# A change to a kernel

A Trainium2 kernel in Tile. Each change is traced through the code before it is run; then its result is given, and at the end why.

## The reference

~~~python
import numpy as np
import jax
import jax.numpy as jnp
def _softmax(x, axis=-1):
    return jax.nn.softmax(x, axis=axis)
def _gelu(x):
    return jax.nn.gelu(x, approximate=True)
def _silu(x):
    return jax.nn.silu(x)
def _sigmoid(x):
    return jax.nn.sigmoid(x)
def _layernorm(x, axis=-1, eps=1e-5):
    m = jnp.mean(x, axis=axis, keepdims=True)
    v = jnp.var(x, axis=axis, keepdims=True)
    return (x - m) / jnp.sqrt(v + eps)
def _scatter_add(tgt, idx, src, axis=0):
    return tgt.at[idx].add(src)
def _segment_sum(src, seg, n):
    return jax.ops.segment_sum(src, seg, n)
kernel_name = 'mk_adj_resnorm_d2_adj_256_a046ff'
def setup_inputs(seed: int = 0):
    np.random.seed(seed)
    _w = jnp.asarray
    def _rec_inputs():
        import jax
        import jax.numpy as jnp
        _gk = jax.random.key(seed)
        x = -0.0003929 + 0.9999 * jax.random.normal(jax.random.fold_in(_gk, 1), (16, 1024, 256), jnp.float32)
        _w = (1.0 + jnp.arange(1024, dtype=jnp.float32)) ** -0.5
        _w = _w / _w.mean()
        _pij = jnp.clip(0.03125 * _w[:, None] * _w[None, :], 0.0, 1.0)
        _a = jax.random.uniform(jax.random.fold_in(_gk, 2), (1024, 1024)) < _pij
        _a = jnp.logical_or(_a, jnp.swapaxes(_a, -1, -2))
        _a = jnp.logical_or(_a, jnp.eye(1024, dtype=bool))
        _af = _a.astype(jnp.float32)
        _af = _af * jax.random.uniform(jax.random.fold_in(_gk, 3), (1024, 1024), jnp.float32, 0.05, 1)
        adj = _af
        return x, adj
    x, adj = _rec_inputs()
    def _L0_gnn_setup():
        import jax, jax.numpy as jnp
        import numpy as np
        EPS = 1e-05
        def _batchnorm(x, gamma, beta):
            mu = jnp.mean(x, axis=0)
            var = jnp.var(x, axis=0)
            return (x - mu) * jax.lax.rsqrt(var + EPS) * gamma + beta
        key = jax.random.key(seed)
        ks = jax.random.split(key, 4)
        b, n, d, h, o = (32, 2048, 256, 512, 256)
        features = jax.random.normal(ks[0], (b, n, d), dtype=jnp.float32)
        A = jax.random.uniform(ks[1], (n, n), dtype=jnp.float32)
        lim1 = float(np.sqrt(6.0 / (d + h)))
        W1 = jax.random.uniform(ks[2], (h, d), minval=-lim1, maxval=lim1, dtype=jnp.float32)
        b1 = jnp.zeros((h,), jnp.float32)
        lim2 = float(np.sqrt(6.0 / (h + o)))
        W2 = jax.random.uniform(ks[3], (o, h), minval=-lim2, maxval=lim2, dtype=jnp.float32)
        b2 = jnp.zeros((o,), jnp.float32)
        g1 = jnp.ones((h,), jnp.float32)
        be1 = jnp.zeros((h,), jnp.float32)
        g2 = jnp.ones((o,), jnp.float32)
        be2 = jnp.zeros((o,), jnp.float32)
        return {'features': features, 'A': A, 'W1': W1, 'b1': b1, 'g1': g1, 'be1': be1, 'W2': W2, 'b2': b2, 'g2': g2, 'be2': be2}
    _L0_gnn_all = _L0_gnn_setup()
    _L0_gnn_in = {k: v for k, v in _L0_gnn_all.items() if k in ('W1', 'b1', 'g1', 'be1', 'W2', 'b2', 'g2', 'be2', )}
    del _L0_gnn_all
    def _L1_gnn_setup():
        import jax, jax.numpy as jnp
        import numpy as np
        HEADS = 4
        key = jax.random.key(seed)
        k1, k2, k3 = jax.random.split(key, 3)
        B, N, C = (16, 1024, 256)
        x = jax.random.normal(k1, (B, N, C), dtype=jnp.float32)
        para = jnp.ones((1, C, 32, 32), dtype=jnp.float32)
        adj = jax.random.normal(k2, (N, N), dtype=jnp.float32)
        kv_w = jax.random.normal(k3, (C, 2 * C), dtype=jnp.float32) * 0.02
        return {'x': x, 'para': para, 'adj': adj, 'kv_w': kv_w}
    _L1_gnn_all = _L1_gnn_setup()
    _L1_gnn_in = {k: v for k, v in _L1_gnn_all.items() if k in ('para', 'kv_w', )}
    del _L1_gnn_all
    return {
        "x": x,
        "adj": adj,
        "L0_gnn_W1": _L0_gnn_in["W1"],
        "L0_gnn_b1": _L0_gnn_in["b1"],
        "L0_gnn_g1": _L0_gnn_in["g1"],
        "L0_gnn_be1": _L0_gnn_in["be1"],
        "L0_gnn_W2": _L0_gnn_in["W2"],
        "L0_gnn_b2": _L0_gnn_in["b2"],
        "L0_gnn_g2": _L0_gnn_in["g2"],
        "L0_gnn_be2": _L0_gnn_in["be2"],
        "L1_gnn_para": _L1_gnn_in["para"],
        "L1_gnn_kv_w": _L1_gnn_in["kv_w"],
    }
def reference(x, adj, L0_gnn_W1, L0_gnn_b1, L0_gnn_g1, L0_gnn_be1, L0_gnn_W2, L0_gnn_b2, L0_gnn_g2, L0_gnn_be2, L1_gnn_para, L1_gnn_kv_w):
    import jax
    import jax.numpy as jnp
    def _L0_gnn_ref(features, A, W1, b1, g1, be1, W2, b2, g2, be2):
        import jax, jax.numpy as jnp
        import numpy as np
        EPS = 1e-05
        def _batchnorm(x, gamma, beta):
            mu = jnp.mean(x, axis=0)
            var = jnp.var(x, axis=0)
            return (x - mu) * jax.lax.rsqrt(var + EPS) * gamma + beta
        b, n, d = features.shape
        A_norm = A + jnp.eye(n, dtype=A.dtype)
        deg = jnp.sum(A_norm, axis=0) + jnp.sum(A_norm, axis=1) - jnp.diagonal(A_norm)
        dinv = jax.lax.rsqrt(deg)
        A_hat = A_norm * dinv[:, None] * dinv[None, :]
        agg = jnp.einsum('nm,bmd->bnd', A_hat, features)
        x = agg.reshape(-1, d)
        h = jax.nn.relu(_batchnorm(x @ W1.T + b1, g1, be1))
        out = h @ W2.T + b2
        out = _batchnorm(out, g2, be2)
        return out.reshape(b, n, -1)
    def _L1_gnn_ref(x, para, adj, kv_w):
        import jax, jax.numpy as jnp
        import numpy as np
        HEADS = 4
        B, N, C = x.shape
        h = HEADS
        hd = C // h
        fea = jnp.transpose(x, (0, 2, 1))
        c_adj = jnp.mean(fea, axis=1)
        diff = c_adj[:, None, :] - c_adj[:, :, None]
        A = jnp.abs(jnp.abs(jax.nn.sigmoid(diff) - 0.5) - 0.5) * 2.0
        A_s = (A + jnp.transpose(A, (0, 2, 1))) * 0.5
        Wg = adj[None, :, :] * A_s
        g = jnp.einsum('bcn,bnm->bcm', fea, Wg)
        g = jax.nn.relu(g * para.reshape(1, C, N))
        q = jnp.transpose(g, (0, 2, 1)).reshape(B, N, h, hd).transpose(0, 2, 1, 3)
        kv = (x @ kv_w).reshape(B, N, 2, h, hd).transpose(2, 0, 3, 1, 4)
        k, v = (kv[0], kv[1])
        scale = (1.0 + 1e-06) / (np.sqrt(hd) + 1e-06)
        attn = jax.nn.softmax(jnp.einsum('bhnd,bhmd->bhnm', q, k) * scale, axis=-1)
        out = jnp.einsum('bhnm,bhmd->bhnd', attn, v)
        return out.transpose(0, 2, 1, 3).reshape(B, N, C)
    x = _layernorm(x + _L0_gnn_ref(x, adj, L0_gnn_W1, L0_gnn_b1, L0_gnn_g1, L0_gnn_be1, L0_gnn_W2, L0_gnn_b2, L0_gnn_g2, L0_gnn_be2), axis=-1)
    x = _layernorm(x + _L1_gnn_ref(x, L1_gnn_para, adj, L1_gnn_kv_w), axis=-1)
    return x
~~~

## The kernel

This version passes the check below. Parts that the changes do not touch are left out, as marked.

~~~python
from contextlib import ExitStack
import concourse.bass as bass
import concourse.tile as tile
from concourse import mybir
from concourse.bass import ts
from concourse.masks import make_identity
from concourse._compat import with_exitstack
F32 = mybir.dt.float32
AF = mybir.ActivationFunctionType
OP = mybir.AluOpType
AX = mybir.AxisListType
PSUM = bass.MemoryType.PSUM
DRAM = bass.MemoryType.DRAM
P = 128
# ... lines 15 to 33 left out
):
    nc = tc.nc
    B, N, C = x.shape
    H = W1.shape[0]
    NT = N // P
    CT = C // P
    HT = H // P
    FB = 512
    NH = N // FB
    HD = C // HEADS
    scale = (1.0 + 1e-6) / (HD**0.5 + 1e-6)
    const = ctx.enter_context(tc.tile_pool(name="const", bufs=1))
    dram = ctx.enter_context(tc.tile_pool(name="dram", bufs=1, space=DRAM))
# ... lines 47 to 59 left out
    def load_vec(src, n, name):
        t = const.tile([P, n], F32, name=name)
        with nc.allow_non_contiguous_dma(reason="a few hundred numbers"):
# ... lines 63 to 71 left out
    o_dram = {(b, h): dram.tile([NT // NH, CD, P], F32, name=f"o{b}_{h}") for b in range(B) for h in range(NH)}
    x1_dram = {
        (b, j): dram.tile([CT, 2 * P, P], F32, name=f"x1_{b}_{j}") for b in range(2, B) for j in range(NT // 2)
# ... lines 75 to 81 left out
    def seven(product, u, v, out, done=lambda i, j: None):
        nc.scalar.copy(u, product(1))
        yield
        nc.vector.tensor_add(out[0][0], product(2), u)
        done(0, 0)
        yield
        nc.vector.tensor_add(u, product(6), u)
        yield
        nc.vector.tensor_add(v, product(7), u)
        yield
        nc.vector.tensor_add(out[1][0], product(4), v)
        done(1, 0)
        yield
        p = product(5)
# ... lines 96 to 99 left out
        nc.vector.tensor_add(out[0][1], product(3), u)
        done(0, 1)
        yield
    with ExitStack() as l0:
# ... lines 104 to 107 left out
        st1 = w0.tile([P, HT, B * NH, 6], F32, name="st1")
        units = [(b, h) for b in range(B) for h in range(NH)]
# ... lines 110 to 112 left out
        st2 = w0.tile([P, CT, B * NH, 6], F32, name="st2")
# ... lines 114 to 129 left out
        with ExitStack() as ph1:
# ... lines 131 to 134 left out
            ps = ph1.enter_context(tc.tile_pool(name="ps1", bufs=4, space=PSUM))
            adj_r = adj.rearrange("(c p) m -> p c m", p=P)
            A = []
            for i in range(0, NT, 2):
                t = hp.tile([P, 2, N], F32, tag="h", name=f"A{i}")
# ... lines 140 to 155 left out
            AhT = ahp.tile([P, NT, N], F32, name="AhT")
            KB = FB // P
            row = w0.tile([P, NT], F32, name="row")
            col = w0.tile([P, NH, NT], F32, name="col")
            diag = w0.tile([P, NT], F32, name="diag")
            scr = w0.tile([P, P], F32, name="scr")
            junk = aggp.tile([P, CT, N], F32, tag="agg", name="junk")
            for h in range(NH):
                rows = range(h * KB, (h + 1) * KB)
                for i in rows:
# ... lines 166 to 174 left out
                for j in range(NT):
                    p = ps.tile([P, FB], F32, tag="ah"[j % 2], name="pat")
                    for k, i in enumerate(rows):
# ... lines 178 to 197 left out
            for c in range(HT):
# ... lines 199 to 201 left out
                nc.scalar.copy(W1T[:, :, ts(c, P)], p[:, :C].rearrange("p (k f) -> p k f", k=CT))
            for c in range(CT):
# ... lines 204 to 206 left out
                nc.scalar.copy(W2T[:, :, ts(c, P)], p.rearrange("p (k f) -> p k f", k=HT))
            scale_half(0)
            scale_half(1)
            KN = NT // 2
            bq = [[AhT[:, i * KN : (i + 1) * KN, ts(h, FB)] for h in range(NH)] for i in range(2)]
            T = ahp.tile([P, 3, KN, FB], F32, name="T")
            t3, t2_, t4 = (T[:, i] for i in range(3))
            sx = {}
# ... lines 215 to 219 left out
            def blocks_x(b):
                return [[xts[b][:, i * KN : (i + 1) * KN, ts(c, P)] for i in range(2)] for c in range(CT)]
            def sums_x(b):
                if b < B:
                    (x00, x01), (x10, x11) = blocks_x(b)
                    t = xp.tile([P, 3, KN, P], F32, tag="s", name=f"sx{b}")
                    nc.gpsimd.tensor_sub(t[:, 0], x00, x10)
                    nc.gpsimd.tensor_add(x10, x10, x11)
                    nc.gpsimd.tensor_sub(t[:, 1], x10, x00)
                    nc.gpsimd.tensor_sub(t[:, 2], x01, t[:, 1])
                    sx[b] = t
            def aggregate(b):
                g = aggp.tile([P, CT, N], F32, tag="agg", name=f"agg{b}")
                aggT.append(g)
                out_q = [[g[:, c, ts(h, FB)] for h in range(NH)] for c in range(CT)]
                if b == 0:
                    for h in range(NH):
                        for c in range(CT):
# ... lines 238 to 246 left out
                            nc.scalar.copy(out_q[c][h], p)
                            yield
                    sums_b()
                else:
                    (x00, x01), (s1_, x11) = blocks_x(b)
                    s3, s2_, s4 = (sx[b][:, i] for i in range(3))
                    xs = {1: x00, 2: x01, 3: s4, 4: x11, 5: s1_, 6: s2_, 7: s3}
                    bs = {1: bq[0][0], 2: bq[1][0], 3: bq[1][1], 4: t4, 5: bq[0][1], 6: t2_, 7: t3}
                    def product(n):
                        p = ps.tile([P, FB], F32, tag="a", name="pa")
                        for k in range(KN):
                            nc.tensor.matmul(p, xs[n][:, k, :], bs[n][:, k, :], start=(k == 0), stop=(k == KN - 1))
                        return p
                    u, v = (tmp.tile([P, FB], F32, tag=n, name=f"{n}{b}") for n in "uv")
                    yield from seven(product, u, v, out_q)
# ... lines 262 to 265 left out
            def sums_w():
                nc.gpsimd.tensor_add(SW[:, 0], wq[1][0], wq[1][1])
                nc.gpsimd.tensor_sub(SW[:, 1], SW[:, 0], wq[0][0])
                nc.gpsimd.tensor_sub(SW[:, 2], wq[0][0], wq[1][0])
                nc.gpsimd.tensor_sub(SW[:, 3], wq[0][1], SW[:, 1])
            def hidden_blocks(b):
                (b00, b01), (b10, b11) = ([aggT[b][:, c, ts(h, FB)] for h in range(NH)] for c in range(CT))
                ws = {1: wq[0][0], 2: wq[0][1], 3: SW[:, 3], 4: wq[1][1], 5: SW[:, 0], 6: SW[:, 1], 7: SW[:, 2]}
                bs = {1: b00, 2: b10, 3: b11, 4: b10, 5: b01, 6: b00, 7: b01}
                unit = [b * NH + h for h in range(NH)]
                for u in unit:
                    hT[u] = hp.tile([P, HT, FB], F32, tag="h", name=f"hT{u}")
                nc.gpsimd.tensor_sub(b01, b11, b01)
                def half(f):
                    def product(n):
                        p = ps.tile([P, FB], F32, tag="h", name="ph")
                        nc.tensor.matmul(p, ws[n][:, ts(f, P)], bs[n], start=True, stop=True)
                        return p
                    def done(i, h):
                        nc.vector.bn_stats(st1[:, i * (HT // 2) + f, unit[h], :], out_q[i][h])
                    out_q = [[hT[unit[h]][:, i * (HT // 2) + f, :] for h in range(NH)] for i in range(2)]
                    u, v = (tmp.tile([P, FB], F32, tag=f"{n}{f}", name=f"{n}{f}_{b}") for n in "uv")
                    return seven(product, u, v, out_q, done)
                halves = [half(f) for f in range(HT // 2)]
                for k in range(7):
                    for g in halves:
                        next(g)
                    if k == 0:
                        nc.gpsimd.tensor_add(b00, b00, b01)
                    if k == 1:
                        nc.gpsimd.tensor_sub(b10, b10, b00)
                    if k == 3:
                        nc.gpsimd.tensor_sub(b01, b11, b00)
# ... lines 299 to 314 left out
            sums_x(1)
            sums_w()
            for b in range(B):
                other = hidden_blocks(b - 1) if b > 0 else iter(())
                for k, _ in enumerate(aggregate(b)):
                    next(other, None)
                    if b > 0 and k == 3:
                        sums_x(b + 1)
                for _ in other:
                    pass
            for f in range(HT):
                for h in range(NH):
                    u = (B - 1) * NH + h
# ... lines 328 to 330 left out
                    nc.scalar.copy(hT[u][:, f, :], p)
# ... lines 332 to 342 left out
        para_sb = keep.tile([P, CT, N], F32, name="para_sb")
# ... lines 344 to 346 left out
        def load_adj():
            n = len(adjs)
            if n < B * NT:
                t = adjp.tile([P, N], F32, tag="adj", name=f"adj{n}")
                nc.sync.dma_start(t, adj[ts(n % NT, P), :])
                adjs.append(t)
        def load_weights(k):
# ... lines 354 to 357 left out
            if k == NT // 2 + 1:
                nc.sync.dma_start(para_sb, para.rearrange("o (c p) h w -> p c (o h w)", p=P))
        def load(b, j):
            shape = [P, CT, 2 * P] if b == 0 else [P, 2, C]
            yts[b, j] = ldp.tile(shape, F32, tag="yt", name=f"yt{b}_{j}")
            xrs[b, j] = ldp.tile([P, 2, C], F32, tag="xr", name=f"xr{b}_{j}")
# ... lines 364 to 377 left out
        with ExitStack() as ph2:
            yp = ph2.enter_context(tc.tile_pool(name="yp", bufs=3))
            tmp = ph2.enter_context(tc.tile_pool(name="tmp2", bufs=2))
            ps = ph2.enter_context(tc.tile_pool(name="ps2", bufs=8, space=PSUM, reuse_waits="tile"))
# ... lines 382 to 389 left out
            KB_ = KEEP // NH
# ... lines 391 to 394 left out
            def first(u, fs=range(HT)):
                for f in fs:
                    nc.scalar.activation(
                        hT[u][:, f, :], hT[u][:, f, :], AF.Relu, bias=t1[:, f : f + 1], scale=s1[:, f : f + 1]
                    )
            mom = {}
            def second(b, lead, final):
                unit = [b * NH + h for h in range(NH)]
                (b00, b01), (b10, b11) = ([hT[u][:, i * KF : (i + 1) * KF, :] for u in unit] for i in range(2))
                bs = {1: b00, 2: b10, 3: b11, 4: b10, 5: b01, 6: b00, 7: b01}
                nc.vector.tensor_sub(b01, b11, b01)
                ys = [yp.tile([P, CT, FB], F32, tag="y", bufs=4, name=f"y{u}") for u in unit]
                def product(n):
                    p = ps.tile([P, FB], F32, tag="a", name="po")
                    for k in range(KF):
                        nc.tensor.matmul(p, ws[n][:, k, :], bs[n][:, k, :], start=(k == 0), stop=(k == KF - 1))
                    return p
                def done(c, h):
                    nc.vector.bn_stats(st2[:, c, b * NH + h, :], ys[h][:, c, :])
# ... lines 414 to 418 left out
                u, v = (tmp.tile([P, FB], F32, tag=n, name=f"{n}2_{b}") for n in "uv")
                out_q = [[ys[h][:, c, :] for h in range(NH)] for c in range(CT)]
                for k, _ in enumerate(seven(product, u, v, out_q, done)):
                    if k == 0:
                        (nc.vector if lead else nc.gpsimd).tensor_add(b00, b00, b01)
                    if k == 1:
                        nc.gpsimd.tensor_sub(b10, b10, b00)
                    if k == 3:
                        nc.gpsimd.tensor_sub(b01, b11, b00)
# ... lines 428 to 437 left out
            for fs in (range(KF), range(KF, HT)):
                for h in range(NH):
                    for b in pairs[0]:
                        first(b * NH + h, fs)
            for k, pair in enumerate(pairs):
                ahead = [b * NH + h for b in pairs[k + 1] for h in range(NH)] if k + 1 < len(pairs) else []
# ... lines 444 to 446 left out
                if not ahead:
                    for j in range(LDP):
                        load(0, j)
                    for j in range(LDP, NT // 2):
                        t = accp.tile([P, 2, FB], F32, tag="acc", name=f"first{j}")
# ... lines 452 to 455 left out
                for n in range(7):
                    for g in gens:
                        next(g)
                    if 2 <= n and ahead:
                        first(ahead.pop(0))
    NP = HEADS // 2
    den_lo, den_hi = 1e-20, 1e30
    def ln_stats(sm, r, name):
        n = r.shape[1]
        mv = sm.tile([P, n, 2], F32, tag="mv", name=f"mv_{name}")
        for a in range(n):
            st = sm.tile([P, 6], F32, tag="st", bufs=2, name=f"st_{name}_{a}")
            nc.vector.bn_stats(st, r[:, a, :])
            nc.vector.bn_aggr(mv[:, a, :], st)
        rs = sm.tile([P, n], F32, tag="rs", name=f"rs_{name}")
        rsqrt(rs, mv[:, :, 1], EPS)
        return mv, rs
    def ln_apply(r, mv, rs):
        nc.vector.tensor_scalar(r, r, mv[:, 0, 0:1], rs, op0=OP.subtract, op1=OP.mult)
    def fast():
      with ExitStack() as fx:
        pool = lambda name, bufs, **k: fx.enter_context(tc.tile_pool(name=name, bufs=bufs, **k))
# ... lines 478 to 486 stand in the diff
        sm = pool("sm", 10)
        rp = pool("rp", 4)
        ps_s = pool("ps_s", 2, space=PSUM)
        ps_t = pool("ps_t", 4, space=PSUM)
        x1s, x1Ts, css, crows, mvs, wgs = {}, {}, {}, {}, {}, {}
        kTs, qTs, vs, S, E, ACC, O, OT, DT = {}, {}, {}, {}, {}, {}, {}, {}, {}
        pg, hcs = {}, {}
        def bn2(b, j):
            for c in range(CT):
                t = yts[b, j][:, c, :]
                nc.scalar.activation(t, t, AF.Identity, bias=t2[:, c : c + 1], scale=s2[:, c : c + 1])
        def constants_q():
            with nc.allow_non_contiguous_dma(reason="a few hundred numbers"):
                for k, t in enumerate((s2, t2)):
                    nc.sync.dma_start(st2_dram[k].rearrange("(k p) -> p k", p=P), t)
                for q in range(NQ):
                    nc.sync.dma_start(
                        stq[q * Q : (q + 1) * Q], st2_dram.rearrange("s (d e) -> e s d", e=Q)
                    )
        def bn2_q(b, j):
            y = yts[b, j].rearrange("p a (d n) -> p a d n", n=Q)
            for k, op in enumerate((OP.mult, OP.add)):
                sc = stq[:, k, :].unsqueeze(1).unsqueeze(3).to_broadcast([P, 2, C // Q, Q])
                nc.gpsimd.tensor_tensor(y, y, sc, op)
        def rows(b, j):
# ... lines 512 to 519 stand in the diff
                p = ps_t.tile([P, 2, C], F32, tag="t", name="py")
                for a in range(2):
                    for c in range(CT):
                        nc.tensor.transpose(p[:, a, ts(c, P)], yts[b, j][:, c, ts(a, P)], ident)
                x1s[b, j] = x1p.tile([P, 2, C], F32, tag="x1", name=f"x1_{b}_{j}")
                nc.vector.tensor_add(x1s[b, j], p, xrs[b, j])
            mv, rs = ln_stats(sm, x1s[b, j], f"a{b}_{j}")
            nm = sm.tile([P, 2], F32, tag="nm", name=f"nm_a{b}_{j}")
            for a in range(2):
                nc.gpsimd.tensor_scalar(
                    nm[:, a : a + 1], mv[:, a, 0:1], rs[:, a : a + 1], -1.0, op0=OP.mult, op1=OP.mult
                )
            mvs[b, j] = nm, rs
        def ln1_b(b, j):
            nm, rs = mvs.pop((b, j))
            for a in range(2):
                r = x1s[b, j][:, a, :]
                i = 2 * j + a
                nc.scalar.activation(
                    r, r, AF.Identity, bias=nm[:, a : a + 1], scale=rs[:, a : a + 1], accum_out=css[b][:, i : i + 1]
                )
        XB = {}
        def put_x1(b, j):
            for c in range(CT):
                nc.sync.dma_start(
                    x1_dram[b, j][c].rearrange("(a p) f -> p a f", p=P), x1s[b, j][:, :, ts(c, P)]
                )
        def get_x1(b, j):
            t = XB[b, j] = ldp.tile([P, CT * 2 * P], F32, tag="yt", name=f"xb{b}_{j}")
            blk = x1_dram[b, j].rearrange("c (m n) (q f) -> q n (c m) f", n=Q, q=NQ)
            for q in range(NQ):
                nc.sync.dma_start(
# ... lines 552 to 557 stand in the diff
            for a in range(2):
                for c in range(CT):
                    nc.tensor.transpose(p[:, c, ts(a, P)], x1s[b, j][:, a, ts(c, P)], ident)
            nc.vector.tensor_copy(x1Ts[b][:, :, ts(j, 2 * P)], p)
        def means(b):
            nc.vector.tensor_scalar_mul(css[b], css[b], 1.0 / C)
            hcs[b] = sm.tile([P, NT], F32, tag="hcs", bufs=2, name=f"hcs_{b}")
            nc.vector.tensor_scalar_mul(hcs[b], css[b], 0.5)
        def crow(b):
            crows[b] = crp.tile([P, N], F32, tag="crow", name=f"crow_{b}")
            if b == 0:
                for h in range(NH):
                    p = ps_t.tile([P, FB], F32, tag="t", name="pc")
                    for k in range(FB // P):
                        j = h * (FB // P) + k
                        nc.tensor.transpose(p[:, ts(k, P)], css[b][:, j : j + 1].to_broadcast([P, P]), ident)
                    nc.scalar.copy(crows[b][:, ts(h, FB)], p)
                return
            p = ps_t.tile([P, FB], F32, tag="t", name="pc")
            nc.tensor.transpose(p[:NT, :P], css[b], ident)
            t = crows[b][:NT, :P]
            nc.scalar.copy(t, p[:NT, :P])
            nc.sync.dma_start(c_dram[b], t)
# ... lines 581 to 595 stand in the diff
            nc.vector.scalar_tensor_tensor(t, t, 1.0, adjs[b * NT + i], op0=OP.add, op1=OP.mult)
            load_adj()
        def gate(b, i):
            wg_a(b, i)
            for k in range(i - 2, i + 1) if i == NT - 1 else (i - 2,):
                if k >= 0:
                    wg_b(b, k)
        def keys(b, c, h):
            if h == 0:
                kTs[b, c] = kp.tile([P, N], F32, tag="kT", name=f"kT_{b}_{c}")
            p = ps_t.tile([P, FB], F32, tag="t", name="pk")
            for k in range(CT):
                nc.tensor.matmul(
                    p, kvw[:, k, ts(c, P)], x1Ts[b][:, k, ts(h, FB)], start=(k == 0), stop=(k == CT - 1)
                )
            (nc.vector.tensor_copy if b == 0 else nc.scalar.copy)(kTs[b, c][:, ts(h, FB)], p)
# ... lines 612 to 618 stand in the diff
                        p[:, ts(a, C)],
                        x1Ts[b][:, k, ts(j + a, P)],
                        kvw[:, k, C:],
                        start=(k == 0),
# ... lines 623 to 639 stand in the diff
            b, s = divmod(g, NS)
            hf, pair, cp = s // (NP * NT // 2), s // (NT // 2) % NP, s % (NT // 2)
            return b, hf, pair, cp
        def scores(g):
            b, hf, pair, cp = step(g)
            for a in range(2):
                cb = 2 * cp + a
                t = ps_s.tile([P, 2, FB], F32, tag="s", name=f"s{g}_{a}")
                for r in range(2):
                    for h in range(2):
                        nc.tensor.matmul(
                            t[r * HD : (r + 1) * HD, h, :],
                            kTs[b, pair][h * HD : (h + 1) * HD, ts(2 * cb + r, HD)],
                            qTs[b, pair, hf][h * HD : (h + 1) * HD, :],
# ... lines 654 to 657 left out
        def exps(g):
            for a in range(2):
                E[g, a] = ep.tile([P, 2, FB], F32, tag="e", name=f"e{g}_{a}")
# ... lines 661 to 669 left out
        def by_pe(b, hf):
            return b == B - 1 and hf == NH - 1
        def attend(g):
            b, hf, pair, cp = step(g)
            if cp == 0:
                O[b, hf, pair] = [ps_t.tile([P, FB], F32, tag="t", name=f"o{g}_{r}") for r in range(2)]
# ... lines 676 to 687 left out
            if cp == NT // 2 - 1:
                t = otp.tile([P, FB], F32, tag=f"ot{pair}", bufs=1, name=f"ot{g}")
                o = O.pop((b, hf, pair))
                nc.scalar.copy(t, o[0])
# ... lines 692 to 700 left out
        def dens(b, hf):
            p = ps_t.tile([P, FB], F32, tag="t", name="pd")
# ... lines 703 to 707 left out
            DT[b, hf] = otp.tile([P, FB], F32, tag="dt", bufs=1, name=f"dt{b}_{hf}")
            nc.scalar.copy(DT[b, hf], p)
# ... lines 710 to 713 left out
        KB = FB // P
        def recips(b, hf):
            p = ps_t.tile([P, KB, P], F32, tag="t", name="pr")
# ... lines 717 to 723 left out
        def back(b, j):
            hf, k = divmod(2 * j, KB)
            p = OB[b, j] = ps_t.tile([P, 2, C], F32, tag="t", name="pf")
# ... lines 727 to 729 left out
        def fetch_o(b, j):
            hf, k = divmod(2 * j, KB)
            t = OB[b, j] = otp.tile([P, 2, CD], F32, tag="ob", bufs=2, name=f"ob{b}_{j}")
# ... lines 733 to 738 left out
        def finish_a(b, j):
# ... lines 740 to 742 left out
            if by_pe(b, hf):
                r = pool_r[0].tile([P, 2, C], F32, tag=pool_r[1], name=f"r_{b}_{j}")
                p = OB.pop((b, j))
            else:
                t = pool_r[0].tile([P, 2, CD], F32, tag=pool_r[1], name=f"r_{b}_{j}")
# ... lines 748 to 757 left out
            nc.vector.tensor_add(r, r, x1s.pop((b, j)))
            mv, rs = ln_stats(sm, r, f"z{b}_{j}")
            nm = sm.tile([P, 2], F32, tag="nm", name=f"nm_{b}_{j}")
# ... lines 761 to 765 left out
        def finish_b(b, j):
            r, rs, nm = R.pop((b, j))
            for a in range(2):
                nc.scalar.activation(
                    r[:, a, :], r[:, a, :], AF.Identity, bias=nm[:, a : a + 1], scale=rs[:, a : a + 1]
# ... lines 771 to 773 left out
        def range_so_far():
            flat = RD[:, :last, :].rearrange("p a h -> p (a h)")
            for k, op in enumerate((OP.max, OP.max, OP.min, OP.min)):
# ... lines 777 to 781 left out
        def range_all():
# ... lines 783 to 785 left out
            nc.vector.tensor_reduce(mm[:, 1:2], flat, AX.X, OP.min)
            nc.vector.tensor_scalar(mm[:, 2:3], mm[:, 0:1], 1.0 / den_lo, None, op0=OP.is_le)
            nc.vector.tensor_scalar(mm[:, 3:4], mm[:, 1:2], 1.0 / den_hi, None, op0=OP.is_ge)
            pf = ps_t.tile([P, FB], F32, tag="t", name="pflag")
            nc.tensor.matmul(pf[:1, :2], ones, mm[:, 2:4], start=True, stop=True)
            bad = sm.tile([1, 2], F32, tag="bad", bufs=1, name="bad")
            nc.vector.tensor_scalar(bad, pf[:1, :2], -1.0, float(P), op0=OP.mult, op1=OP.add)
            badi.append(keep.tile([1, 1], mybir.dt.int32, name="badi"))
            nc.vector.tensor_add(badi[0], bad[:, 0:1], bad[:, 1:2])
        NS = NT // 2 * NP * NH
        NC = NS // 2
        NK = NT // 2
        at, between = {}, {}
# ... lines 799 to 806 stand in the diff
                put(b, t, dens, b, hf)
                if by_pe(b, hf):
                    put(b, t, recips, b, hf)
                for k in range(KB // 2):
                    j = hf * (KB // 2) + k
                    if b * NH + hf < B * NH - 3:
                        t_f, t_a, t_b = (t + 1, t + 2 + k, t + 6 + k) if hf == 0 else (t + 1, t + 4 + k, t + 6 + k)
                    elif not by_pe(b, hf):
                        t_f, t_a, t_b = t, t + 2 * k, t + 2 + 2 * k if b < B - 1 else (t + 2, NC + 1)[k]
                        if b == B - 1 and k == 0:
                            between[(b * NC + t_b) * 2 + NK // 2] = [(finish_b, (b, j))]
                            t_b = None
                    else:
                        t_f, t_a, t_b = t, t + 1 + k, t + 2 + k
                    put(b, t_f, back if by_pe(b, hf) else fetch_o, b, j)
                    if t_a == t:
                        between[(b * NC + t) * 2 + NK // 2] = [(finish_a, (b, j))]
                    else:
                        put(b, t_a, finish_a, b, j)
                    if t_b is not None:
                        put(b, t_b, finish_b, b, j)
            if b == 0:
                continue
            if b > 1:
                put(b - 2, 2, begin, b)
                for j in range(NT // 2):
                    put(b - 2, j, load, b, j)
                    put(b - 2, j + 1, bn2_q, b, j)
                    put(b - 2, j + 2, rows, b, j)
                    put(b - 2, j + 2, ln1_a, b, j)
                    put(b - 2, j + 3, ln1_b, b, j)
                    put(b - 2, j + 3, put_x1, b, j)
                    put(b - 2, 5 + j // 2 * 2, get_x1, b, j)
                    put(b - 2, min(6 + j, NC), x1_v, b, j)
                put(b - 2, NC - 2, means, b)
                put(b - 2, NC - 1, crow, b)
            i = 0
            for t, n in enumerate(WG):
                for i in range(i, i + n):
                    put(b - 1, t, gate, b, i)
                i += 1
            kv = [(keys, (b, c, h)) for h in range(NH) for c in range(CT)]
            kv += [(values, (b, j)) for j in range(0, NT, 2)]
            for t, n in enumerate(KV):
# ... lines 851 to 871 stand in the diff
                upto = len(many) * (k + 1) // (len(few) + 1)
                res += many[done:upto] + [fa]
                done = upto
            return res + many[done:]
        def arrange(pieces):
            first = []
            gates = [fa for fa in pieces if fa[0] is gate]
# ... lines 879 to 886 stand in the diff
                order.remove(few_pe[0])
                order.insert(0, few_pe[0])
            for fa in few:
# ... lines 890 to 899 stand in the diff
            for fs, k in (((dens, back), 1), ((recips,), 2)):
                k = ([n for n, fa in enumerate(order) if fa[0] in long] + [len(order)] * 3)[k]
                order[k:k] = [fa for fa in alone if fa[0] in fs]
            if any(fa[0] is dens for fa in alone):
# ... lines 904 to 910 stand in the diff
        PG0 = []
        def graph0(k):
            if k == 0:
                PG0.extend(ps_s.tile([P, 2, FB], F32, tag="s", name=f"pg0_{h}") for h in range(NH))
            for h in range(NH):
                for c in range(CT):
# ... lines 917 to 923 stand in the diff
            if k == NT - 1:
                for h in range(NH):
                    for c in range(CT):
                        queries(0, c, h, PG0[h][:, c, :])
        begin(0)
        constants_q()
        for j in range(NT // 2):
            bn2(0, j)
        for j in range(NT // 2 - 1):
            ln1_a(0, j)
        ln1_b(0, 0)
        x1_t(0, 0)
        ln1_a(0, NT // 2 - 1)
        load(1, 0)
        load(1, 1)
        for j in range(1, NT // 2):
            ln1_b(0, j)
        x1_t(0, 1)
        values(0, 0)
        keys(0, 0, 0)
        means(0)
        x1_t(0, 2)
        x1_t(0, 3)
        bn2_q(1, 0)
        bn2_q(1, 1)
        crow(0)
        gate0(0)
        keys(0, 1, 0)
        for c in range(CT):
            keys(0, c, 1)
        gate0(1)
        rows(1, 0)
        ln1_a(1, 0)
        load(1, 2)
        values(0, 2)
        gate0(2)
        values(0, 4)
        values(0, 6)
        rows(1, 1)
        ln1_a(1, 1)
        load(1, 3)
        begin(1)
        second_rows = {
            0: [(bn2_q, 2)],
            1: [(bn2_q, 3)],
            2: [(ln1_b, 0)],
            3: [(rows, 2), (ln1_a, 2), (ln1_b, 1)],
            4: [(x1_t, 0), (rows, 3), (ln1_a, 3)],
            5: [(ln1_b, 2), (x1_t, 1)],
            6: [(ln1_b, 3), (means, None), (x1_t, 2), (crow, None)],
            7: [(x1_t, 3)],
        }
        def opening(s):
            k = s + NC
            if 0 <= k < NC:
# ... lines 979 to 981 left out
                for f, j in second_rows[k]:
                    f(1) if j is None else f(1, j)
        for t in range(-NC // 2, max(max(at) // 2, nsteps // NK - 1) + 1):
            g = NK * t
            now = [p for s in (2 * t, 2 * t + 1) for p in [(opening, (s,))] + arrange(at.get(s, []))]
            behind = max((k + 1 for k, fa in enumerate(now) if is_short(fa)), default=0)
# ... lines 988 to 1010 left out
    def general(b):
      with ExitStack() as gx:
        one = gx.enter_context(tc.tile_pool(name="one", bufs=1))
        two = gx.enter_context(tc.tile_pool(name="two", bufs=2))
        sm = gx.enter_context(tc.tile_pool(name="smg", bufs=2))
        ps_s = gx.enter_context(tc.tile_pool(name="gs", bufs=1, space=PSUM))
        ps_t = gx.enter_context(tc.tile_pool(name="gt", bufs=2, space=PSUM))
        ps_o = gx.enter_context(tc.tile_pool(name="go", bufs=1, space=PSUM))
        yt = one.tile([P, CT, N], F32, name="g_yt")
# ... lines 1020 to 1026 left out
        x1T = one.tile([P, CT, N], F32, name="g_x1T")
# ... lines 1028 to 1032 left out
        for j in range(NT):
            r = x1[:, j, :]
            p = ps_t.tile([P, FB], F32, tag="t", name="g_py")
# ... lines 1036 to 1040 left out
            p = ps_t.tile([P, FB], F32, tag="t", name="g_px")
            for c in range(CT):
                nc.tensor.transpose(p[:, ts(c, P)], r[:, ts(c, P)], ident)
            nc.scalar.copy(x1T[:, :, ts(j, P)], p[:, :C].rearrange("p (c n) -> p c n", c=CT))
        nc.vector.tensor_scalar_mul(cs, cs, 1.0 / C)
        crow = one.tile([P, N], F32, name="g_crow")
        for j in range(NT):
            p = ps_t.tile([P, FB], F32, tag="t", name="g_pc")
            nc.tensor.transpose(p[:, :P], cs[:, j : j + 1].to_broadcast([P, P]), ident)
            nc.scalar.copy(crow[:, ts(j, P)], p[:, :P])
        wg = one.tile([P, NT, N], F32, name="g_wg")
        for i in range(NT):
            t = wg[:, i, :]
            nc.scalar.activation(t, crow, AF.Abs, bias=cs[:, i : i + 1], scale=-1.0)
            nc.scalar.activation(t, t, AF.Tanh, scale=-0.5)
            at_ = two.tile([P, N], F32, tag="adj", name=f"g_adj{i}")
            nc.sync.dma_start(at_, adj[ts(i, P), :])
            nc.vector.scalar_tensor_tensor(t, t, 1.0, at_, op0=OP.add, op1=OP.mult)
        kT = one.tile([P, CT, N], F32, name="g_kT")
        qT = one.tile([P, CT, N], F32, name="g_qT")
        v = one.tile([P, NT, C], F32, name="g_v")
        for c in range(CT):
            for h in range(NH):
                p = ps_t.tile([P, FB], F32, tag="t", name="g_pk")
                for k in range(CT):
                    nc.tensor.matmul(
                        p, kvw[:, k, ts(c, P)], x1T[:, k, ts(h, FB)], start=(k == 0), stop=(k == CT - 1)
                    )
                nc.scalar.copy(kT[:, c, ts(h, FB)], p)
                p = ps_t.tile([P, FB], F32, tag="t", name="g_pg")
                for k in range(NT):
                    nc.tensor.matmul(
                        p, x1[:, k, ts(c, P)], wg[:, k, ts(h, FB)], start=(k == 0), stop=(k == NT - 1)
                    )
                qs = qT[:, c, ts(h, FB)]
                nc.vector.tensor_mul(qs, p, para_sb[:, c, ts(h, FB)])
                nc.vector.tensor_scalar(qs, qs, 0.0, scale, op0=OP.max, op1=OP.mult)
        for j in range(NT):
            p = ps_t.tile([P, FB], F32, tag="t", name="g_pv")
            for k in range(CT):
                nc.tensor.matmul(p[:, :C], x1T[:, k, ts(j, P)], kvw[:, k, C:], start=(k == 0), stop=(k == CT - 1))
            nc.scalar.copy(v[:, j, :], p[:, :C])
        for i in range(NT):
            o = ps_o.tile([P, C], F32, tag="o", name="g_o")
            den = sm.tile([P, HEADS], F32, tag="den", name="g_den")
            for h in range(HEADS):
                p0 = (h % 2) * HD
                s = ps_s.tile([P, N], F32, tag="s", name="g_s")
                for m in range(NH):
                    nc.tensor.matmul(
                        s[:, ts(m, FB)],
                        qT[p0 : p0 + HD, h // 2, ts(i, P)],
# ... lines 1093 to 1098 left out
                e = two.tile([P, N], F32, tag="e", name="g_e")
                nc.scalar.activation(e, s, AF.Exp, bias=nm, scale=1.0, accum_out=den[:, h : h + 1])
                et = two.tile([P, N], F32, tag="et", name="g_et")
                for m in range(NH):
                    p = ps_t.tile([P, FB], F32, tag="t", name="g_pe")
# ... lines 1104 to 1136 left out
def kernel(**inputs):
# ... lines 1138 to 1150 left out
    for i, (shape, dtype) in enumerate(_OUTS):
# ... lines 1152 to 1158 left out
~~~

## The check

Each version is built for the chip and then run in the instruction-level simulator with its race detector on. The run must end, and the outputs must be finite and agree with the reference within bounds. A version can fail by a data race, a semaphore race, a deadlock, NaN or inf, wrong values, a read of memory that it has not written, or a refusal by the build. The simulator fills memory that was never written with NaN and refuses most reads of bytes that still belong to an earlier tile. Tile gives a tile its slot at its first write; tiles of one tag take their slots in the order in which the code first writes them, while other ready work may be reordered; a deadlock over slots is found when the kernel is built.

## Change 1, to the kernel above

~~~diff
--- before.py
+++ after.py
@@ -478,9 +478,10 @@
         x1p = pool("x1p", 12)
         x1Tp = pool("x1Tp", 1)
         crp = pool("crp", 1)
-        wgp = pool("wgp", NT)
+        wgp = pool("wgp", 1)
         kp = pool("kp", 2 * CT)
-        qp = pool("qp", 2 * CT + 1)
+        qp = pool("qp", 2 * CT + 2)
+        sxp = pool("sxp", 1)
         vp = pool("vp", 2)
         ep = pool("ep", 6)
         otp = pool("otp", 3)
@@ -512,8 +513,11 @@
             x1s[b, j] = x1p.tile([P, 2, C], F32, tag="x1", name=f"x1_{b}_{j}")
             nc.vector.transpose(x1s[b, j].rearrange("p a c -> p (a c)"), yts[b, j].rearrange("p a c -> p (a c)"))
             nc.vector.tensor_add(x1s[b, j], x1s[b, j], xrs[b, j])
+        def x1T_tile(b):
+            x1Ts[b] = x1Tp.tile([P, CT, N], F32, tag="x1T", name=f"x1T_{b}")
         def begin(b):
-            x1Ts[b] = x1Tp.tile([P, CT, N], F32, tag="x1T", name=f"x1T_{b}")
+            if b < 2:
+                x1T_tile(b)
             css[b] = sm.tile([P, NT], F32, tag="cs", bufs=2, name=f"cs_{b}")
         def ln1_a(b, j):
             if b == 0:
@@ -552,6 +556,8 @@
                     t[q * Q : (q + 1) * Q].rearrange("p (m f) -> p m f", f=Q), blk[q]
                 )
         def x1_v(b, j):
+            if j == 0:
+                x1T_tile(b)
             nc.vector.transpose(x1Ts[b][:, :, ts(j, 2 * P)], XB.pop((b, j)).rearrange("p (c n) -> p c n", c=CT))
         def x1_t(b, j):
             p = ps_t.tile([P, CT, 2 * P], F32, tag="t", name="px")
@@ -581,15 +587,16 @@
             nc.sync.dma_start(crows[b], c_dram[b].rearrange("j p -> (j p)").partition_broadcast(P))
         SIGNED = 5
         def wg_a(b, i):
-            t = wgp.tile([P, N], F32, tag="wg", name=f"wg_{b}_{i}")
-            wgs[b, i] = t
+            if i == 0:
+                wgs[b] = wgp.tile([P, NT, N], F32, tag="wg", name=f"wg_{b}")
+            t = wgs[b][:, i, :]
             if i < SIGNED:
                 nc.scalar.activation(t, crows[b], AF.Tanh, bias=hcs[b][:, i : i + 1], scale=-0.5)
             else:
                 nc.scalar.activation(t, crows[b], AF.Abs, bias=css[b][:, i : i + 1], scale=-1.0)
                 nc.scalar.activation(t, t, AF.Tanh, scale=-0.5)
         def wg_b(b, i):
-            t = wgs[b, i]
+            t = wgs[b][:, i, :]
             if i < SIGNED:
                 ti = t.bitcast(mybir.dt.int32)
                 nc.vector.tensor_scalar(ti, ti, -(2**31), None, op0=OP.bitwise_or)
@@ -612,7 +619,10 @@
         def values(b, j):
             if j == 0:
                 vs[b] = vp.tile([P, NT, C], F32, tag="v", name=f"v_{b}")
-            p = ps_t.tile([P, FB], F32, tag="t", name="pv")
+            if b > 0 and j >= 4:
+                p = ps_s.tile([P, 2, FB], F32, tag="s", name="pv")[:, 0, :]
+            else:
+                p = ps_t.tile([P, FB], F32, tag="t", name="pv")
             for a in range(2):
                 for k in range(CT):
                     nc.tensor.matmul(
@@ -623,17 +633,70 @@
                         stop=(k == CT - 1),
                     )
             nc.scalar.copy(vs[b][:, j : j + 2, :], p.rearrange("p (a c) -> p a c", a=2))
-        def graph(b, m):
-            h, c, k = m // (CT * NT), m // NT % CT, m % NT
+        SX, PB = {}, {}
+        KN = NT // 2
+        def block_w(b, i, h):
+            return wgs[b][:, i * KN : (i + 1) * KN, ts(h, FB)]
+        def block_x(b, c, i, j):
+            return x1s[b, i * KN // 2 + j][:, :, ts(c, P)]
+        def sums_x(b, k):
             if k == 0:
-                pg[b] = ps_t.tile([P, FB], F32, tag="t", name="pg")
-            nc.tensor.matmul(
-                pg[b], x1s[b, k // 2][:, k % 2, ts(c, P)], wgs[b, k][:, ts(h, FB)], start=(k == 0), stop=(k == NT - 1)
-            )
-            if k == NT - 1:
-                queries(b, c, h, pg[b])
+                SX[b] = sxp.tile([P, 2, KN, P], F32, tag="sx", name=f"sx{b}")
+            for j in range(KN // 2):
+                p, q = (SX[b][:, n, 2 * j : 2 * j + 2, :] for n in range(2))
+                x00, x01, x10, x11 = (block_x(b, c, i, j) for c in range(2) for i in range(2))
+                if k == 0:
+                    nc.gpsimd.tensor_add(p, x10, x11)
+                    nc.gpsimd.tensor_sub(p, p, x00)
+                    nc.gpsimd.tensor_sub(q, x00, x10)
+                else:
+                    nc.gpsimd.tensor_add(q, x10, x11)
+                    nc.gpsimd.tensor_sub(p, x01, p)
+        def sums_w(b, n):
+            (b00, b01), (b10, b11) = ([block_w(b, i, h) for h in range(NH)] for i in range(2))
+            if n == 3:
+                nc.vector.tensor_sub(b01, b11, b01)
+            elif n == 2:
+                nc.vector.tensor_add(b00, b00, b01)
+            elif n == 4:
+                nc.vector.tensor_sub(b10, b10, b00)
+            else:
+                nc.vector.tensor_sub(b01, b11, b00)
+        def queries_tile(b, c, h):
+            qTs[b, c, h] = qp.tile([P, FB], F32, tag="qT", name=f"qT_{b}_{c}_{h}")
+            return qTs[b, c, h]
+        def product(b, n):
+            c, i = {2: (0, 1), 4: (1, 1)}.get(n, (0, 0))
+            w = {1: (0, 0), 2: (1, 0), 3: (1, 1), 4: (1, 0), 5: (0, 1), 6: (0, 0), 7: (0, 1)}[n]
+            bank = {1: 0, 6: 0, 7: 0, 4: 0, 2: 1, 5: 2, 3: 2}[n]
+            if n in (1, 2, 5):
+                PB[b, bank] = ps_t.tile([P, FB], F32, tag="t", name=f"pg{bank}")
+            for k in range(KN):
+                x_ = block_x(b, c, i, k // 2)[:, k % 2, :] if n in (1, 2, 4) else SX[b][:, n in (7, 5), k, :]
+                nc.tensor.matmul(
+                    PB[b, bank],
+                    x_,
+                    block_w(b, *w)[:, k, :],
+                    start=(k == 0 and n in (1, 2, 5)),
+                    stop=(k == KN - 1),
+                    skip_group_check=n in (3, 4, 6, 7),
+                )
+            if n == 1:
+                t = queries_tile(b, 0, 0)
+                queries_tile(b, 1, 0)
+                nc.scalar.copy(t, PB[b, 0])
+            if n in (6, 7):
+                nc.scalar.copy(queries_tile(b, n - 6, 1), PB[b, 0])
+        def collect(b, c, h):
+            t, p = qTs[b, c, h], PB[b, {(0, 0): 1, (1, 0): 0}.get((c, h), 2)]
+            if (c, h) != (1, 0):
+                nc.vector.tensor_add(t, p, t)
+                p = t
+            nc.vector.tensor_mul(t, p, para_sb[:, c, ts(h, FB)])
+        def relu(b, c, h):
+            nc.scalar.activation(qTs[b, c, h], qTs[b, c, h], AF.Relu, scale=scale)
         def queries(b, c, h, p):
-            qs = qTs[b, c, h] = qp.tile([P, FB], F32, tag="qT", name=f"qT_{b}_{c}_{h}")
+            qs = queries_tile(b, c, h)
             nc.vector.tensor_mul(qs, p, para_sb[:, c, ts(h, FB)])
             nc.vector.tensor_scalar(qs, qs, 0.0, scale, op0=OP.max, op1=OP.mult)
         def step(g):
@@ -799,8 +862,7 @@
         def put(w, t, f, *a):
             at.setdefault(w * NC + t, []).append((f, a))
         WG = (3, 3, 2)
-        KV = (2, 3, 3)
-        QG = (4, 6, 5, 5, 6, 6)
+        KV = (2, 3, 1)
         for b in range(B):
             for hf in range(NH):
                 t = (hf + 1) * (NC // NH)
@@ -851,21 +913,48 @@
                 for _ in range(n):
                     f, a = kv.pop(0)
                     put(b - 1, t, f, *a)
-            m = 0
-            for t, n in enumerate(QG):
-                for m in range(m, m + n):
-                    put(b - 1, NC - len(QG) + t, graph, b, m)
-                m += 1
+            for t, f, *a in (
+                (2, sums_x, 0),
+                (3, sums_w, 3),
+                (3, sums_w, 2),
+                (4, product, 2),
+                (4, product, 1),
+                (4, values, 4),
+                (4, product, 6),
+                (5, collect, 0, 0),
+                (5, values, 6),
+                (5, product, 7),
+                (5, sums_w, 4),
+                (5, sums_x, 1),
+                (5, sums_w, 1),
+                (6, product, 5),
+                (6, relu, 0, 0),
+                (6, product, 4),
+                (7, collect, 1, 1),
+                (7, product, 3),
+                (7, collect, 1, 0),
+                (7, collect, 0, 1),
+                (NC, relu, 1, 0),
+                (NC + 1, relu, 0, 1),
+                (NC + 1, relu, 1, 1),
+            ):
+                put(b - 1, t, f, b, *a)
         put(B - 1, 4, range_so_far)
         put(B - 1, NC + 2, range_all)
         nsteps = B * NS
-        order = (dens, recips, x1_t, finish_a, fetch_o, finish_b, x1_v, rows, ln1_a, ln1_b, put_x1, get_x1, means, load, crow)
+        order = (dens, recips, x1_t, finish_a, fetch_o, finish_b, relu, x1_v, rows, ln1_a, collect, ln1_b, put_x1, get_x1, means, load, crow)
         rank = {f: k for k, f in enumerate(order)}
+        def rank_of(fa):
+            f, a = fa
+            return -1 if f is collect and a[1:] == (1, 1) else rank.get(f, len(rank))
+        def is_last(fa):
+            f, a = fa
+            return f in (sums_w, sums_x) or f is collect and a[1:] == (0, 1)
         short = (dens, recips, x1_t, back)
         def is_short(fa):
             f, a = fa
             return f in short
-        long = (keys, values, graph)
+        long = (keys, values, product)
         def spread(few, many):
             res, done = [], 0
             for k, fa in enumerate(few):
@@ -879,8 +968,9 @@
             many = [fa for fa in pieces if fa[0] in long]
             first += [fa for fa in pieces if fa[0] is bn2_q]
             alone = [fa for fa in pieces if fa[0] in (dens, back, recips, crow)]
-            few = [fa for fa in pieces if fa not in first + gates + many + alone]
-            few.sort(key=lambda fa: rank.get(fa[0], len(rank)))
+            end = [fa for fa in pieces if is_last(fa)]
+            few = [fa for fa in pieces if fa not in first + gates + many + alone + end]
+            few.sort(key=rank_of)
             few_pe = [fa for fa in few if is_short(fa)]
             order = spread(many, few_pe) if len(many) < len(few_pe) else spread(few_pe, many)
             if few_pe and many and order[0][0] in long:
@@ -890,10 +980,10 @@
                 if not is_short(fa):
                     at_ = 0
                     for k, o in enumerate(order):
-                        if o[0] in rank and rank[o[0]] <= rank.get(fa[0], len(rank)):
+                        if o[0] in rank and rank_of(o) <= rank_of(fa):
                             at_ = k + 1
                     order.insert(at_, fa)
-            if any(fa[0] is graph for fa in many):
+            if len(many) < 2:
                 order = gates + order
             else:
                 order = spread(order, gates)
@@ -904,7 +994,7 @@
                 k = [fa[0] for fa in order].index(dens)
                 late = [fa for fa in order[:k] if fa[0] is fetch_o]
                 order = [fa for fa in order[:k] if fa not in late] + [order[k]] + late + order[k + 1 :]
-            return first + order + [fa for fa in alone if fa[0] is crow]
+            return first + order + end + [fa for fa in alone if fa[0] is crow]
         def gate0(i):
             wg_a(0, i)
             wg_b(0, i)
@@ -917,7 +1007,7 @@
                     nc.tensor.matmul(
                         PG0[h][:, c, :],
                         x1s[0, k // 2][:, k % 2, ts(c, P)],
-                        wgs[0, k][:, ts(h, FB)],
+                        wgs[0][:, k, ts(h, FB)],
                         start=(k == 0),
                         stop=(k == NT - 1),
                     )
~~~

### Trace

1. The hunks, in order.
 - Pools: `wgp` goes from NT slots to 1, `qp` from 5 to 6, and `sxp` is new with one slot.
 - `begin`: the `x1T` tile for b >= 2 is no longer made there; `x1_v` makes it at j == 0.
 - `wg_a`/`wg_b`: eight [P, N] tiles become slices of one [P, NT, N] tile.
 - `values`: for b > 0 and j >= 4 the PSUM tile comes from `ps_s`, tag "s".
 - `graph` is replaced by `sums_x`, `sums_w`, `product`, `collect`, `relu` over PSUM banks 0, 1, 2 of tag "t".
 - Schedule: `KV` becomes (2, 3, 1), `QG` is replaced by a table of steps.
 - `arrange`: new ranks, an `end` list, a changed rule for gates.
 - `graph0` reads `wgs[0][:, k, ...]`.

2. Sizes. N = 1024, C = 256, P = 128, so NT = 8, CT = 2, NH = 2, FB = 512, KN = 4. `wgp` held 8 x 4 KiB and now holds one 32 KiB tile, which is equal. `sxp` adds 2·4·128·4 = 4 KiB and `qp` adds 2 KiB. The full total is not printed, so no sum can be formed.

3. `x1T`: does x1_v(b, 0) overwrite data still read for b-1? It runs at step 6 of window b-2. The last reader of the old tile, `values` with j = 6, is put at step 5 of that window. The read precedes the write in code order and the slot serialises them; closed.

4. `wgs`: the one slot passes to the next b at its step 0 gate. The last product of the former, product 3, stands at step 7 of the previous window; closed. Inside the tile, `wg_b` on slice 7 ends at step 2, because `WG` = (3, 3, 2) and `gate` flushes at i == NT - 1. Step 3 therefore finds all slices finished.

5. PSUM slots of "t": four. `O` holds two per pair. Bank 1 lives from step 4 to collect(0,0) at step 5, bank 0 from step 4 to collect(1,0) at 7, bank 2 from 6 to 7. That gives at most 2 + 2. `dens` at step 4 is inserted before the second long piece, so it meets two `O` and bank 1, and its copy frees it at once. `crow` comes after `end`, hence after collect(0,1). No cycle shows in the printed lines.

6. `has_written` in bank 0: product 1 has start at k == 0, then 6, 7 and 4 have start False. The Trainium skill states that a matmul without `first_mm` adds where the bit is set, and that a synchronised read in the middle of a group is allowed. The copies after products 1, 6 and 7 are such reads, and Tile orders them against TensorE by bank. Each bank is its own tile, so no other `first_mm` clears those bits; closed.

7. `qT`: product 1 calls `queries_tile(b, 1, 0)`, yet that tile is first written at collect(1,0) in step 7, by `tensor_mul(t, p, ...)` with p the bank. No read precedes it. Six slots cover four older tiles plus two new; the third new one comes at step 5, when the half-0 tiles of the former b are past their scores. Closed.

8. The algebra. With a = X blocks by (c, i) and b = W blocks by (i, h): `sums_x` 0 gives S2 = a10 + a11 - a00 in p and S3 = a00 - a10 in q; `sums_x` 1 gives S1 = a10 + a11 in q and S4 = a01 - S2 in p. `sums_w` works in place: 3 puts T3 = b11 - b01 into b01, 2 puts T2 = b00 + T3 into b00, 4 puts b10 - T2 into b10, 1 puts T1 = b11 - T2 into b01. Then c01 = P1+P6+P5+P3, c10 = P1+P6+P7+P4, c11 = P1+P6+P7+P5 and c00 = P1+P2, provided P1 = a00·b00 with the original b00.

9. Does each product meet the right version of its block?
 - Product 2 at step 4 reads b10; sums_w 4 is at step 5's end. Right.
 - Product 6 at step 4 wants T2 in b00 and S2 in p; sums_w 2 is at step 3, sums_x 0 at step 2. Right.
 - Product 7 at step 5 wants T3 and S3; sums_x 1 and sums_w 1 stand in `end` of step 5. Right.
 - Products 5 and 4 at step 6 and 3 at step 7 find S1, T1, b10 - T2, S4 and b11. Right.
 - Product 1 at step 4 reads `block_w(b, 0, 0)`, since `1: (0, 0)`. The table holds `(3, sums_w, 2)` and `(4, product, 1)`.

10. Can product 1 still precede sums_w 2? `put` keys are (b-1)·8 + 3 = 3 and (b-1)·8 + 4 = 4 for b = 1. `now` is built over `s in (2 * t, 2 * t + 1)`, so step 3 belongs to t = 1 and step 4 to t = 2. `arrange` only permutes within one step, and `end` puts sums_w 3 then 2 last inside step 3, still before step 4. The lines that run `now` are left out, but the printed loop makes the list for t = 2 in a later trip. Product 1 is not a short piece, so `behind` does not concern it.

11. Result for b = 1..15: P1 becomes a00·T2 = a00·(b00 + b11 - b01). The error a00·(b11 - b01) enters c00 through `nc.scalar.copy(t, PB[b, 0])`, and c01, c10, c11 through bank 0. Tile orders the Vector write before the TensorE read, so there is no race; the numbers are finite. All four query blocks are wrong for every b from 1 on, a graph term over half the nodes.

12. Remaining order: collect(1,1) has rank -1, so it is inserted at position 0, ahead of product 3, and reads P5 alone in bank 2. collect(0,1) is in `end`, after product 3. Both right. `relu` applies max with a positive scale, the same as the former op pair.

13. Weighing: slots, banks and space show no failure. The overwritten b00 is certain on every schedule and feeds attention queries of 15 of 16 batches. The skew in the logits is as large as the gates themselves, so the later normalisation is unlikely to hide it. The forecast is finite but wrong outputs.

Verdict before the run: it gives wrong values (chance of passing: 5 in 100).

### Result

The version gave wrong values.

~~~text
output 0 (16, 1024, 256): relative error 3.383e-02 (under 2e-2 is asked for); farthest at (13, 6, 181): -2.2604105472564697 for -1.349478006362915
~~~

## Trying a fix

Steps 9 to 11 found it: `product` 1 at table step 4 reads b00 after `sums_w` 2 at step 3 turned it into T2. The 3.383e-02 at batch 13 fits wrong queries from b = 1 on. A repair must order product 1, then `sums_w` 2, then product 6.

~~~diff
--- before.py
+++ after.py
@@ -917,10 +917,10 @@
                 (2, sums_x, 0),
                 (3, sums_w, 3),
-                (3, sums_w, 2),
                 (4, product, 2),
                 (4, product, 1),
                 (4, values, 4),
-                (4, product, 6),
+                (4, sums_w, 2),
                 (5, collect, 0, 0),
+                (5, product, 6),
                 (5, values, 6),
                 (5, product, 7),
~~~

`arrange` puts `sums_w` 2 in `end` of step 4, behind product 1, and product 6 opens the products of step 5, ahead of product 7 and of `sums_x` 1, which overwrites S2. Bank 0 keeps the order 1, 6, 7, 4, and no PSUM bank opens earlier or closes later. Two `qT` tiles are now first written in step 5; six slots still suffice. The left-out loop that issues the pieces is the remaining risk, a small one. Chance of passing: 91 in 100.

The patched version passed the check.

The run confirms the cause: with `sums_w` 2 behind product 1 and product 6 behind that sum, the outputs agree; the patched version was not run on a chip. The patch cures the fault and keeps the change whole. It gives up product 6 beside product 1 in step 4. That product 1 must come before `sums_w` 2 holds only for the in-place sum: a separate 8 KiB tile for T2, read by product 6 and by `sums_w` 4 and 1, would free product 1 of that order, if space allows; the sum must precede product 6 either way. The message gives 3.383e-02 for output 0; batch 13 is only where the farthest element lies. No run tested the two moves apart.

## Why change 1 failed

An in-place sum must follow the last reader of the old value. The rule comes from the code: Tile keeps the order in which the code issues a write and a read of the same block, whether or not the algebra wants it. Before the change `graph` read slices that nothing wrote after `wg_b`, until the next b. A chip given the failing order would compute the same wrong product (not run).

The trace in hindsight. The forecast was right. Steps 8 to 11 decided it, and they hold. Recounted: 8·1024·4 bytes is 32 KiB, 2·4·128·4 is 4 KiB, the keys for b = 1 are 3 and 4, and 15 of 16 batches are hit.

Step 10 leaned on the left-out loop that runs `now`, and step 5 on "No cycle shows in the printed lines". The failing version ran to its end with wrong values, so no deadlock stopped it, and the patched version, which changes nothing but the order in the table, passed; both fit those steps. Step 13's "as large as the gates themselves" was an estimate; the measured error is about 1.7 times the bound, so the outcome held with a modest margin.

To carry over. When a change overwrites an operand in place, as the sums of this seven-product scheme do, list for each reader which version of each block it needs, and check that every reader of the old version is issued before the write that replaces it, and every reader of the new version after it.
